# A change to a kernel

A Trainium2 kernel in raw Bass. Each change is traced through the code before it is run; then its result is given, and at the end why.

## The inputs

From the reference program:

~~~python
kernel_name = 'mk_decoder_preln_d2_seqx_r8_105e98'
~~~

The reference program's inputs, by name, type and shape:

~~~text
x: float32 [16, 128, 256]
ctx_1024: float32 [16, 128, 128]
mask_BxS2_bf1: bool [16, 128]
L0_attn_Wqkv: float32 [768, 256]
L0_attn_Wout: float32 [256, 256]
L0_xattn_Wq: float32 [256, 2048]
L0_xattn_Wk: float32 [128, 2048]
L0_xattn_Wv: float32 [128, 2048]
L0_xattn_Wo: float32 [2048, 256]
L0_xattn_gq: float32 [128]
L0_xattn_gk: float32 [128]
L0_ffn_router_weight: float32 [8, 256]
L0_ffn_sh_gate: float32 [1024, 256]
L0_ffn_sh_up: float32 [1024, 256]
L0_ffn_sh_down: float32 [256, 1024]
L0_ffn_r_gate: float32 [128, 256]
L0_ffn_r_up: float32 [128, 256]
L0_ffn_r_down: float32 [256, 128]
L1_attn_Wq: float32 [256, 256]
L1_attn_bq: float32 [256]
L1_attn_Wk: float32 [256, 64]
L1_attn_bk: float32 [64]
L1_attn_Wv: float32 [256, 64]
L1_attn_bv: float32 [64]
L1_attn_Wo: float32 [256, 256]
L1_attn_bo: float32 [256]
L1_xattn_Wq: float32 [256, 2048]
L1_xattn_Wk: float32 [128, 1024]
L1_xattn_Wv: float32 [128, 1024]
L1_xattn_Wo: float32 [2048, 256]
L1_ffn_gate_w: float32 [1024, 256]
L1_ffn_up_w: float32 [1024, 256]
L1_ffn_down_w: float32 [256, 1024]
~~~

## The kernel

This version passes the check below. Parts that the changes do not touch are left out, as marked.

~~~python
import numpy as np
import concourse.bass as bass
from concourse import mybir
from contextlib import ExitStack
F32 = mybir.dt.float32
BF16 = mybir.dt.bfloat16
F32R = mybir.dt.float32r
I32 = mybir.dt.int32
HIGH_BITS = -(1 << 12)
ALU = mybir.AluOpType
ACT = mybir.ActivationFunctionType
AX = mybir.AxisListType
P = 128
BATCHES = 16
PARTS = ((0, 0), (0, 1), (1, 0))
EMBED = 256
EC = EMBED // P
LN_EPS = 1e-5
NEG = -1e30
def nonneg(count):
    return max(count, 0) if isinstance(count, int) else count
class Chain:
    def __init__(self, engine, sem, per):
        self.engine, self.sem, self.per = engine, sem, per
# ... lines 25 to 42 left out
class Core:
    def __init__(self, nc, ctx):
# ... lines 45 to 62 left out
        self.banks = [ctx.enter_context(nc.psum_tensor(f"bank{n}", [P, 512], F32)) for n in range(8)]
# ... lines 64 to 74 left out
        self.core, self.nc, self.name, self.ctx = core, core.nc, name, ctx
        self.h = self.sbuf("h", [P, EMBED], F32)
        self.hT = self.sbuf("hT", [P, EC, P], F32)
# ... lines 78 to 86 left out
    def sbuf(self, name, shape, dtype=F32):
        return self.ctx.enter_context(self.nc.sbuf_tensor(f"{self.name}_{name}", shape, dtype))
# ... lines 89 to 92 left out
        last = [s.num for s in self.core.semaphores[1 - self.parity]]
# ... lines 94 to 129 left out
        self.core, self.batches = layer.core, batches
# ... lines 131 to 135 left out
        core, columns = self.core, slice(first, first + self.batches)
# ... lines 137 to 148 left out
        core, columns = self.core, slice(first, first + self.batches)
# ... lines 150 to 191 left out
def load_weights(sp, core, n, dram, places=None, parts=2):
# ... lines 193 to 203 left out
def batch_there(b):
    return not isinstance(b, int) or 0 <= b < BATCHES
def causal_attention(nc, core, dram, weights, next_weights, high_weights, low_weights):
# ... lines 207 to 214 left out
    with ExitStack() as ctx:
        layer = Layer(core, n, "causal", ctx)
        sem, sbuf = layer.sem, layer.sbuf
# ... lines 218 to 234 left out
        hT = [layer.hT, place(EC * P, "p (c t) -> p c t", c=EC)]
# ... lines 236 to 250 left out
        bank_h, bank_qk, bank_qkT = core.banks[5:8]
# ... lines 252 to 285 left out
        def _(pool):
# ... lines 287 to 305 left out
            def split_weights(b, s):
# ... lines 307 to 311 left out
                pool.tensor_tensor(slice_of(high_weights, b), part, slice_of(low_weights, b).bitcast(F32),
                                   ALU.subtract).then_inc(weights_split, 1)
# ... lines 314 to 625 left out
def pool_round(pool, scratch, out, step, done):
    step(pool.tensor_tensor(scratch.scaled[:, :], scratch.scaled[:, :], scratch.rounder[:, :], ALU.add))
    step(pool.tensor_tensor(scratch.scaled[:, :], scratch.scaled[:, :], scratch.rounder[:, :], ALU.subtract))
# ... lines 629 to 636 left out
def there(i):
    return not isinstance(i, int) or 0 <= i < TOTAL_GROUPS
# ... lines 639 to 650 left out
def normed_cross_attention(nc, core, dram, next_weights, high_weights, low_weights):
# ... lines 652 to 656 left out
    with ExitStack() as ctx:
        layer = Layer(core, n, "cross1", ctx)
        sem, sbuf = layer.sem, layer.sbuf
# ... lines 660 to 666 left out
        probsT = [sbuf(f"{half}_probsT", [P, PER, P], F32R) for half in ("high", "low")]
        heads = [[sbuf(f"{half}_heads{x}", [P, PER, P], F32R) for half in ("high", "low")] for x in range(2)]
        wo_split = [sbuf(f"{half}_wo", [P, HEADS, EMBED], F32R) for half in ("high", "low")]
        context = [sbuf(f"context{s}", [P, P]) for s in range(2)]
        context_halves = [[sbuf(f"{half}_context{s}", [P, P], F32R) for half in ("high", "low")] for s in range(2)]
        high = [sbuf(f"high{s}", [P, EC + 1, P], F32R) for s in range(2)]
        low = [sbuf(f"low{s}", [P, EC + 1, P], F32R) for s in range(2)]
# ... lines 674 to 702 left out
        def fused_weights(k, half):
            return wo_split[half][:, 2 * k:2 * k + 2, :].rearrange("p h n -> p (h n)")
        def loads(b, s):
            return 16 * ((b - s) // 2 + 1) if isinstance(b, int) else (b - s) * 8 + 16
# ... lines 707 to 721 left out
        def _(pool):
# ... lines 723 to 745 left out
            def low_context(b, s):
                pool.wait_ge(context_high, b + 1)
                pool.tensor_tensor(context_halves[s][1][:, :], context[s][:, :],
                                   context_halves[s][0][:, :].bitcast(F32), ALU.subtract).then_inc(context_low, 1)
            def step(t, s):
                for g in range(GROUPS):
# ... lines 752 to 762 left out
                    if isinstance(i, int) and i == -1:
# ... lines 764 to 766 left out
        def _(act):
# ... lines 768 to 770 left out
            def copy_high(b, s):
                act.wait_ge(layer.hT_filled, b + 1)
                act.wait_ge(q_filled, nonneg(GROUPS * (b - 1)))
                act.wait_ge(k_filled, nonneg(GROUPS * (b - 1)))
                act.activation(high[s][:, :, :], bank_kT[:, 0:EMBED + P].rearrange("p (c t) -> p c t", t=P),
                               ACT.Copy).then_inc(high_ready, 1)
# ... lines 777 to 813 left out
            for k in range(FUSED):
                copy_fused(k)
                if k == TURNED_AFTER:
                    copy_high(0, 0)
            act.wait_ge(small_ready, 1)
            def step(t, s):
                for g in range(GROUPS):
                    i = GROUPS * t + g
                    if g == 1 and batch_there(t + 1) and i > 0:
                        copy_high(t + 1, 1 - s)
# ... lines 824 to 840 left out
        def _(dve):
            def fused_lows(k):
                dve.wait_ge(fused_high, k + 1)
                dve.tensor_tensor(fused_weights(k, 1), fused_banks[k][:, :], fused_weights(k, 0).bitcast(F32),
                                  ALU.subtract).then_inc(fused_low, 1)
# ... lines 846 to 867 left out
            def make_low_heads(i, x):
                dve.wait_ge(heads_high, i + 1)
                dve.tensor_tensor(heads[x][1][:, :, :], four(bank_out), heads[x][0][:, :, :].bitcast(F32),
                                  ALU.subtract).then_inc(heads_low, 1)
            def make_low_probsT(i):
                dve.wait_ge(probsT_high, i + 1)
                dve.tensor_tensor(probsT[1][:, :, :], four(bank_probsT), probsT[0][:, :, :].bitcast(F32), ALU.subtract)\
# ... lines 875 to 883 left out
            def make_low(b, s):
                dve.wait_ge(high_ready, b + 1)
                dve.tensor_tensor(low[s][:, :, :], bank_kT[:, 0:EMBED + P].rearrange("p (c t) -> p c t", t=P),
                                  high[s][:, :, :].bitcast(F32), ALU.subtract).then_inc(halves_ready, 1)
            layer.dve_normalise(dve, 0)
            for k in range(FUSED):
                fused_lows(k)
                if k == TURNED_AFTER:
                    make_low(0, 0)
# ... lines 893 to 900 left out
            def step(t, s):
                for g in range(GROUPS):
# ... lines 903 to 909 left out
                    if g == 1 and batch_there(t + 1) and i > 0:
                        make_low(t + 1, 1 - s)
# ... lines 912 to 929 left out
                    if isinstance(i, int) and i == -1:
# ... lines 931 to 933 left out
        def _(pe):
            pe.wait_ge(core.weights_loaded[n], 16 * WEIGHT_PARTS)
            def turn(bank, sources, filled):
                for j, source in enumerate(sources):
                    last = pe.transpose(bank[:, j * P:(j + 1) * P], source, core.ident[:, :])
                last.then_inc(filled, 1)
            def turn_h(b, s):
                pe.wait_ge(layer.h_ready, b + 1)
                pe.wait_ge(context_loaded[s], loads(b, s))
                pe.wait_ge(kT_ready, nonneg(GROUPS * (b - 1) + 2))
                turn(bank_kT, [layer.h[:, 0:P], layer.h[:, P:2 * P], context[s][:, :]], layer.hT_filled)
            for k in range(FUSED):
# ... lines 946 to 952 left out
                if k == TURNED_AFTER:
                    turn_h(0, 0)
            def add_halves(out, s, chunks, first_column, g):
                jobs = [(c, a, b) for c in chunks for a, b in PARTS]
                for k, (c, a, b) in enumerate(jobs):
                    at = first_column + c % EC * HEADS * D + g * PER * D
                    half = (high, low)[a][s]
                    last = pe.matmul(out, half[:, c, :], split_weights[b][:, at:at + PER * D],
# ... lines 961 to 1019 left out
            def step(t, s):
                for g in range(GROUPS):
# ... lines 1022 to 1029 left out
                    if turned_h is not None:
                        turn_h(t + 1, 1 - s)
# ... lines 1032 to 1047 left out
def pair_there(p):
    return not isinstance(p, int) or 0 <= p < PAIRS
# ... lines 1050 to 1052 left out
INTER = 1024
GATE_UP_JOBS, TURNED_EARLY = 2 * EC * INTER // 512, 4
def gate_up_job(k):
    return k % (2 * EC) // EC, k % EC, k // (2 * EC)
def job_source(weights, k, i):
    w, c, half = gate_up_job(k)
    at = w * EC * INTER + (4 * half + i) * EMBED + c * P
    return weights[:, at:at + P]
def job_target(split, k):
    w, c, half = gate_up_job(k)
    at = w * EC * INTER + c * INTER + half * 512
    return split[:, at:at + 512]
def masked_cross_attention(nc, core, dram, next_weights, quantised_h, split):
# ... lines 1066 to 1068 left out
    BOTH = 2
# ... lines 1070 to 1076 left out
    with ExitStack() as ctx:
        layer = Layer(core, n, "cross4", ctx)
        sem, sbuf = layer.sem, layer.sbuf
# ... lines 1080 to 1091 left out
        wo_split = [sbuf(f"{half}_wo", [P, HEADS, EMBED], F32R) for half in ("high", "low")]
        areas = [region[:, k * JOBS * P:(k + 1) * JOBS * P] for k in range(6)]
        qT, probs, probsT = ([four(a) for a in areas[2 * k:2 * k + 2]] for k in range(3))
        heads = [[sbuf(f"{half}_heads{x}", [P, JOBS, P], F32R) for half in ("high", "low")] for x in range(2)]
        hT = [[sbuf(f"{half}_hT{s}", [P, EC, BOTH, P], F32R) for half in ("high", "low")] for s in range(2)]
# ... lines 1097 to 1109 left out
        scratch = [Scratch(layer, f"weights{k}", SLICE) for k in range(2)]
# ... lines 1111 to 1122 left out
        bank_q, bank_h, bank_scores = core.banks[0], core.banks[1], core.banks[2:4]
# ... lines 1124 to 1130 left out
        high_ready, low_ready = sem("high_ready"), sem("low_ready")
# ... lines 1132 to 1142 left out
        FUSED_BANKS = (0, 2, 3, 4, 5, 6, 7, 0, 2, 3, 4, 5, 6, 7, 4, 5)
        TURNED_AFTER = (2, 5)
        FIRST_LAID = 2
        def fused_weights(k, half):
            if k < FUSED_QK:
                c, g = k // HEADS_PER_BANK, k % HEADS_PER_BANK
                return wqk_split[half][:, c, g * 512:(g + 1) * 512]
            h = (k - FUSED_QK) * 2
            return wo_split[half][:, h:h + 2, :].rearrange("p h n -> p (h n)")
        def pair_ahead(p):
            return pair_there(p) and (not isinstance(p, int) or BOTH * p < QUANTISED_AHEAD)
        def loads(p, s):
            return 16 * ((p - s) // 2 + 1) if isinstance(p, int) else (p - s) * 8 + 16
# ... lines 1156 to 1175 left out
        def _(pool):
# ... lines 1177 to 1186 left out
            def round_h(q, part):
# ... lines 1188 to 1192 left out
                elif part == 1:
                    pool.wait_ge(h_round_chain, base + 1)
                    pool.tensor_tensor(scaled[:, :], scaled[:, :], rounder[:, :], ALU.subtract)\
# ... lines 1196 to 1223 left out
        def _(act):
# ... lines 1225 to 1230 left out
            def copy_hT(b, p, s, k):
# ... lines 1232 to 1234 left out
                act.activation(contextT[s][:, k, :], bank_h[:, EMBED:EMBED + P], ACT.Copy)
                act.activation(hT[s][0][:, :, k, :], bank_h[:, 0:EMBED].rearrange("p (c t) -> p c t", c=EC),
# ... lines 1237 to 1313 left out
        def _(dve):
# ... lines 1315 to 1317 left out
            dve.tensor_scalar(key_bias[:, :], core.mask[:, :], 1.0, -NEG, ALU.subtract, ALU.mult)\
# ... lines 1319 to 1359 left out
            def make_low_hT(b, s, k):
                dve.wait_ge(high_ready, b + 1)
                dve.tensor_tensor(hT[s][1][:, :, k, :], bank_h[:, 0:EMBED].rearrange("p (c t) -> p c t", c=EC),
                                  hT[s][0][:, :, k, :].bitcast(F32), ALU.subtract).then_inc(low_ready, 1)
            for k in range(FUSED):
                dve.wait_ge(fused_high, k + 1)
                dve.tensor_tensor(fused_weights(k, 1), core.banks[FUSED_BANKS[k]][:, :],
                                  fused_weights(k, 0).bitcast(F32), ALU.subtract).then_inc(fused_low, 1)
                if k in TURNED_AFTER:
                    make_low_hT(TURNED_AFTER.index(k), 0, TURNED_AFTER.index(k))
            def make_low_heads(i, x):
                dve.wait_ge(heads_high, i + 1)
                dve.tensor_tensor(heads[x][1][:, :, :], four(bank_out), heads[x][0][:, :, :].bitcast(F32),
                                  ALU.subtract).then_inc(heads_low, 1)
# ... lines 1374 to 1385 left out
            def scale_slice(b, k):
                if isinstance(b, int) and b == 0:
# ... lines 1388 to 1399 left out
            def make_low_late_weights():
                for k in range(TURNED_EARLY):
                    dve.wait_ge(turned_high, k + 1)
                    dve.tensor_tensor(job_target(split[1], k), core.banks[k][:, :], job_target(split[0], k).bitcast(F32),
                                      ALU.subtract).then_inc(turned_low, 1)
# ... lines 1405 to 1447 left out
        def _(pe):
            pe.wait_ge(core.weights_loaded[n], 16 * WEIGHT_PARTS)
            def fuse(k):
                if FUSED_BANKS[k] in FUSED_BANKS[:k]:
                    pe.wait_ge(fused_low, max(j for j in range(k) if FUSED_BANKS[j] == FUSED_BANKS[k]) + 1)
                bank = core.banks[FUSED_BANKS[k]]
                if k < FUSED_QK:
                    c, g = k // HEADS_PER_BANK, k % HEADS_PER_BANK
                    for j in range(HEADS_PER_BANK):
                        h = g * HEADS_PER_BANK + j
                        last = pe.matmul(bank[:, j * P:(j + 1) * P], wqT[:, h, c * P:(c + 1) * P], wkT[:, h // SHARE, :],
                                         start=True, stop=True)
                else:
                    for j in range(2):
                        h = (k - FUSED_QK) * 2 + j
                        last = pe.matmul(bank[:, j * EMBED:(j + 1) * EMBED], wvT[:, h // SHARE, :], wo[:, h, :],
                                         start=True, stop=True)
                last.then_inc(fused_filled, 1)
            def turn(bank, sources, filled):
                for j, source in enumerate(sources):
                    last = pe.transpose(bank[:, j * P:(j + 1) * P], source, core.ident[:, :])
                last.then_inc(filled, 1)
            def turn_h(b, p, s, k):
                pe.wait_ge(layer.h_ready, b + 1)
                if k == 0:
                    pe.wait_ge(keys_loaded[s], loads(p, s))
                pe.wait_ge(low_ready, nonneg(b))
                turn(bank_h, [layer.h[:, 0:P], layer.h[:, P:2 * P], keys[s][:, k, :]], layer.hT_filled)
            for k in range(FUSED):
                fuse(k)
                if k in TURNED_AFTER:
                    turn_h(TURNED_AFTER.index(k), 0, 0, TURNED_AFTER.index(k))
            def project_q(i, p, s, g):
                if i == 0:
                    pe.wait_ge(fused_low, 8)
                if g == 0:
                    pe.wait_ge(low_ready, BOTH * (p + 1))
                pe.wait_ge(qT_ready, nonneg(i))
                jobs = [(c, a, b) for c in range(EC) for a, b in PARTS]
                for j in range(PER):
                    h = g * PER + j
                    for m, (c, a, b) in enumerate(jobs):
                        last = pe.matmul(bank_q[:, j * BOTH * P:(j + 1) * BOTH * P],
                                         wqk_split[b][:, c, h * D:(h + 1) * D],
                                         hT[s][a][:, c, :, :].rearrange("p b t -> p (b t)"),
# ... lines 1493 to 1534 left out
            def turn_late_weights(jobs):
                pe.wait_ge(slice_rounded, -(-2 * EC * INTER // SLICE))
                pe.wait_ge(low_ready, BATCHES)
# ... lines 1538 to 1543 left out
            def step(t, s):
                for g in range(GROUPS):
# ... lines 1546 to 1551 left out
                    if g in (2, 5) and pair_there(t + 1) and i > 0:
                        k = (g - 2) // 3
                        turn_h(BOTH * (t + 1) + k, t + 1, 1 - s, k)
# ... lines 1555 to 1567 left out
def gated_mlp(nc, core, dram, next_weights):
    n = 2
    INTER, EXPERTS = 1024, 8
    TILES = INTER // P + 1
    QUAD = 4
# ... lines 1573 to 1578 left out
    with ExitStack() as ctx:
        layer = Layer(core, n, "mlp", ctx)
        sem, sbuf = layer.sem, layer.sbuf
        region = core.region[n % 2]
        split_weights = [sbuf(f"{name}_weights", [P, ROUTER_AT], F32R) for name in ("high", "low")]
# ... lines 1584 to 1587 left out
        hT = [sbuf(f"{name}_hT", [P, EC, QUAD * P], F32R) for name in ("high", "low")]
# ... lines 1589 to 1591 left out
        halves = [[sbuf(f"{name}_inner{s}", [P, QUAD * P], F32R) for name in ("high", "low")] for s in range(2)]
# ... lines 1593 to 1595 left out
        gap, ratio, both, share, weight_half = (sbuf(f"router{k}", [P, QUAD]) for k in range(5))
        bank_h, bank_y = core.banks[0:2], core.banks[6:8]
        bank_gate, bank_up = [core.banks[2], core.banks[4]], [core.banks[3], core.banks[5]]
        weights_high, weights_low = sem("weights_high"), sem("weights_low")
        high_ready, low_ready = sem("high_ready"), sem("low_ready")
# ... lines 1601 to 1609 left out
        def of_tile(weights, k):
            return weights[:, k * PER_TILE:(k + 1) * PER_TILE]
# ... lines 1612 to 1625 left out
        def _(pool):
            def low_inner(i):
                pool.wait_ge(inner_high, i + 1)
                pool.wait_ge(tile_down, downs(i - 2))
                pool.tensor_tensor(halves[i % 2][1][:, :], inner[i % 2][:, :],
                                   halves[i % 2][0][:, :].bitcast(F32), ALU.subtract).then_inc(inner_low, 1)
# ... lines 1632 to 1645 left out
        def _(act):
# ... lines 1647 to 1652 left out
            def high_h(q):
                for c in range(EC):
                    act.wait_ge(layer.hT_filled, EC * q + c + 1)
                    act.wait_ge(tile_filled, TILES * q)
                    act.activation(hT[0][:, c, :], bank_h[c][:, :], ACT.Copy).then_inc(high_ready, 1)
# ... lines 1658 to 1670 left out
            def copy_strips(q):
                act.wait_ge(strips_filled, q + 1)
                act.wait_ge(logits_filled, q)
                act.activation(strip_logits[:, :], bank_h[0][0:STRIP, :], ACT.Copy).then_inc(strips_copied, 1)
# ... lines 1675 to 1691 left out
        def _(dve):
            share_step = Chain(dve, share_chain, 3)
            tail_step = Chain(dve, layer.tail_chain, STATISTICS_STEPS)
            def low_weights(k):
                dve.wait_ge(weights_high, k + 1)
                dve.tensor_tensor(of_tile(split_weights[1], k), of_tile(region, k),
                                  of_tile(split_weights[0], k).bitcast(F32), ALU.subtract).then_inc(weights_low, 1)
            def normalise(q, j):
# ... lines 1700 to 1703 left out
                dve.tensor_scalar(h[:, j, :], core.batch_x(b), core.column(core.mean, b), core.column(core.rstd, b),
                                  ALU.subtract, ALU.mult).then_inc(layer.h_ready, 1)
            def low_h(q):
                for c in range(EC):
                    dve.wait_ge(high_ready, EC * q + c + 1)
                    dve.tensor_tensor(hT[1][:, c, :], bank_h[c][:, :], hT[0][:, c, :].bitcast(F32), ALU.subtract)\
                       .then_inc(low_ready, 1)
# ... lines 1711 to 1720 left out
            def best_two(q):
                dve.wait_ge(logits_filled, q + 1)
                dve.wait_ge(gap_ready, q)
                for j in range(QUAD):
                    last = dve.max(top[:, j, :], bank_h[1][:, j * EXPERTS:(j + 1) * EXPERTS])
# ... lines 1726 to 1728 left out
                dve.tensor_tensor(gap[:, :].unsqueeze(2), top[:, :, 1:2], top[:, :, 0:1], ALU.subtract)\
# ... lines 1730 to 1738 left out
            def add_routed(q):
                dve.wait_ge(tile_down, downs(TILES * q))
                dve.wait_ge(layer.x_updated, QUAD * q)
                for j in range(QUAD):
                    dve.scalar_tensor_tensor(x_routed[:, j, :], y_of(bank_h, j), weight_half[:, j:j + 1],
# ... lines 1744 to 1769 left out
            dve.tensor_tensor(router_side(1), router, router_side(0).bitcast(F32), ALU.subtract)
# ... lines 1771 to 1798 left out
        def _(pe):
            def turn_h(q):
                pe.wait_ge(routed_added, QUAD * q)
                for c in range(EC):
                    for j in range(QUAD):
                        pe.wait_ge(layer.h_ready, QUAD * q + j + 1)
                        last = pe.transpose(bank_h[c][:, j * P:(j + 1) * P], h[:, j, c * P:(c + 1) * P],
                                            core.ident[:, :])
                    last.then_inc(layer.hT_filled, 1)
            def route_strips(q):
                pe.wait_ge(low_ready, EC * (q + 1))
# ... lines 1810 to 1812 left out
                jobs = [(half, c) for half in range(2) for c in range(EC)]
                for m, (half, c) in enumerate(jobs):
                    last = pe.matmul(bank_h[0][0:STRIP, :], router_sides[:, c, :], hT[half][:, c, :],
                                     start=(m == 0), stop=(m == len(jobs) - 1))
                last.then_inc(strips_filled, 1)
            def add_strips(q):
# ... lines 1819 to 1821 left out
                for j in range(QUAD):
                    last = pe.matmul(bank_h[1][:, j * EXPERTS:(j + 1) * EXPERTS], strip_logits[:, j * P:(j + 1) * P],
                                     strips_to_experts[:, :], start=True, stop=True)
                last.then_inc(logits_filled, 1)
            def gate_and_up(i, k):
# ... lines 1827 to 1830 left out
                for which, bank in enumerate((bank_gate[i % 2], bank_up[i % 2])):
                    for m, (c, a, b) in enumerate(jobs):
                        at = k * PER_TILE + (which * EC + c) * P
                        last = pe.matmul(bank[:, :], split_weights[b][:, at:at + P], hT[a][:, c, :],
                                         start=(m == 0), stop=(m == len(jobs) - 1))
                last.then_inc(tile_filled, 1)
            def down(q, k):
# ... lines 1838 to 1844 left out
                for j in range(QUAD):
                    for m, (a, b) in enumerate(PARTS):
# ... lines 1847 to 1850 left out
                        last = pe.matmul(y_of(bank_h if k == 0 else bank_y, j),
# ... lines 1852 to 1855 left out
            turn_h(0)
            for q in range(QUADS):
# ... lines 1858 to 1866 left out
                if q + 1 < QUADS:
                    turn_h(q + 1)
# ... lines 1869 to 1871 left out
def grouped_attention(nc, core, dram, next_weights):
# ... lines 1873 to 1881 left out
    with ExitStack() as ctx:
        layer = Layer(core, n, "grouped", ctx)
        sem, sbuf = layer.sem, layer.sbuf
# ... lines 1885 to 1941 left out
        def _(pool):
# ... lines 1943 to 1968 left out
            def step(t, s):
# ... lines 1970 to 1978 left out
                if isinstance(t, int) and t == -1:
# ... lines 1980 to 1982 left out
        def _(act):
# ... lines 1984 to 2025 left out
            def copy_hT(b):
                act.wait_ge(layer.hT_filled, b + 1)
                act.wait_ge(v_filled, nonneg(b))
                act.activation(layer.hT[:, :, :], bank_misc[:, 0:EMBED].rearrange("p (c t) -> p c t", c=EC),
# ... lines 2030 to 2045 left out
            def step(t, s):
# ... lines 2047 to 2049 left out
                if batch_there(t + 2) and not (isinstance(t, int) and t == -2):
# ... lines 2051 to 2066 left out
                if isinstance(t, int) and t == -2:
# ... lines 2068 to 2076 left out
                if isinstance(t, int) and t == 1:
# ... lines 2078 to 2080 left out
        def _(dve):
            heads_step = Chain(dve, heads_chain, 1)
            tail_step = Chain(dve, layer.tail_chain, STATISTICS_STEPS)
            def row_maxima(b, s, c, pair):
                dve.wait_ge(scores_filled, GROUPS * b + SLOTS * c + 2 * pair + 2)
                if isinstance(b, int) and b == 0 and c == 0 and pair == 0:
# ... lines 2087 to 2126 left out
            def step(t, s):
# ... lines 2128 to 2143 left out
                if isinstance(t, int) and t == -1:
                    left.dve(dve, LEFT_BY_QUAD)
                if isinstance(t, int) and t == 1:
# ... lines 2147 to 2150 left out
        def _(pe):
# ... lines 2152 to 2192 left out
            def weigh_values(b, s, c):
                pe.wait_ge(probs_ready, GROUPS * b + SLOTS * (c + 1))
                if c == 0:
                    if isinstance(b, int) and b == 0:
# ... lines 2197 to 2203 left out
            def project(wt, first_column):
                for m in range(EC):
                    for c in range(EC):
                        last = pe.matmul(bank_misc[:, first_column + m * P:first_column + (m + 1) * P],
                                         wt[:, c, m * P:(m + 1) * P], layer.hT[:, c, :],
                                         start=(c == 0), stop=(c == EC - 1))
                return last
            def project_keys_and_queries(b):
                pe.wait_ge(layer.hT_ready, b + 1)
                pe.wait_ge(headsT_ready, nonneg(b - 2))
                project(wk, 0)
                project(wq, EMBED).then_inc(q_filled, 1)
            def project_values(b):
                out = bank_misc[:, EMBED:EMBED + GROUPS * D]
                for c in range(EC):
                    last = pe.matmul(out, layer.hT[:, c, :], wv[:, c, :], start=(c == 0), stop=(c == EC - 1))
# ... lines 2220 to 2225 left out
            def turn_h(b):
                pe.wait_ge(layer.h_ready, b + 1)
                for c in range(EC):
                    last = pe.transpose(bank_misc[:, c * P:(c + 1) * P], layer.h[:, c * P:(c + 1) * P],
                                        core.ident[:, :])
                last.then_inc(layer.hT_filled, 1)
# ... lines 2232 to 2244 left out
            def step(t, s):
# ... lines 2246 to 2271 left out
                if batch_there(t + 2):
                    turn_h(t + 2)
                if isinstance(t, int) and t == -2:
# ... lines 2275 to 2283 left out
def mx_mlp(nc, core, dram, out, quantised_h, split):
    n = 5
    TILES = INTER // P
    HALVES = INTER // 512
    WEIGHT_JOBS = 3 * EC * INTER // 512
    SCALE_STEPS = 5
    VERY_LAST, PIECES = BATCHES - 1, 2
    PIECE = INTER // HALVES // PIECES
    TILES_A_PIECE = PIECE // P
    with ExitStack() as ctx:
        layer = Layer(core, n, "mx", ctx)
        sem, sbuf = layer.sem, layer.sbuf
        raw = core.region[n % 2]
# ... lines 2297 to 2303 stand in the diff
        normed_ready = sem("normed_ready")
        shift = sbuf("shift", [P, BATCHES])
        silu = [sbuf(f"silu{j}", [P, 512]) for j in range(HALVES)]
        inner_q = [sbuf(f"inner_q{s}", [P, INTER]) for s in range(2)]
        last_innerT = sbuf("last_innerT", [P, TILES, P])
        innerT = [sbuf(f"{half}_innerT", [P, TILES, P], F32R) for half in ("high", "low")]
        down_split = [sbuf(f"{half}_down", [P, TILES, EMBED], F32R) for half in ("high", "low")]
        result = [sbuf(f"result{s}", [P, EMBED]) for s in range(2)]
        bank_h, bank_turn, bank_y = core.banks[0], core.banks[5:7], core.banks[7]
        bank_gate, bank_up = [core.banks[1], core.banks[3]], [core.banks[2], core.banks[4]]
        weight_banks = [core.banks[k] for k in (5, 6, 7, 3)]
        last_banks = [bank_turn[1], bank_h]
# ... lines 2316 to 2318 left out
        weights_filled, weights_ready, weights_low = sem("weights_filled"), sem("weights_ready"), sem("weights_low")
        shift_ready, high_ready, low_ready = sem("shift_ready"), sem("high_ready"), sem("low_ready")
        half_filled, silu_ready, inner_ready = sem("half_filled"), sem("silu_ready"), sem("inner_ready")
# ... lines 2322 to 2329 left out
        def late(t):
            return QUANTISED_AHEAD + t - 2 if isinstance(t, int) and 2 <= t < 2 + BATCHES - QUANTISED_AHEAD else None
# ... lines 2332 to 2350 left out
        def _(pool):
            inner_step = Chain(pool, round_chain, 2 * HALVES)
# ... lines 2353 to 2357 left out
            def round_inner(b, s):
                inner_step.start(b)
                pool.wait_ge(innerT_filled, nonneg(HALVES * (b - 1)))
                for j in range(HALVES if b != VERY_LAST else HALVES - 1):
                    pool.wait_ge(inner_scaled, HALVES * b + j + 1)
# ... lines 2363 to 2371 left out
        def _(act):
# ... lines 2373 to 2377 left out
            def fetch_h(b):
                if isinstance(b, int) and b >= QUANTISED_AHEAD:
# ... lines 2380 to 2382 left out
            def turned_to_sbuf(jobs):
                for k in jobs:
                    act.wait_ge(weights_filled, k - TURNED_EARLY + 1)
                    if k < GATE_UP_JOBS:
                        act.activation(job_target(split[0], k), weight_banks[k - TURNED_EARLY][:, :], ACT.Copy)\
                           .then_inc(weights_ready, 1)
                    else:
                        m = 2 * (k - GATE_UP_JOBS)
                        act.activation(w_down[:, m:m + 2, :].rearrange("p i n -> p (i n)"), bank_turn[k % 2][:, :],
                                       ACT.Copy).then_inc(weights_ready, 1)
            def copy_high_down():
                act.wait_ge(weights_ready, WEIGHT_JOBS - TURNED_EARLY)
                for m in range(0, TILES, 2):
                    act.activation(down_split[0][:, m:m + 2, :], w_down[:, m:m + 2, :], ACT.Copy).then_inc(down_high, 1)
            def silu_of_gate(i, j):
                act.wait_ge(half_filled, i + 1)
                act.wait_ge(inner_ready, nonneg(i - HALVES + 1))
                act.activation(silu[j][:, :], bank_gate[j][:, :], ACT.Silu).then_inc(silu_ready, 1)
            def copy_innerT(b, j):
                act.wait_ge(innerT_filled, HALVES * b + j + 1)
                act.wait_ge(layer.y_filled, nonneg(b))
# ... lines 2404 to 2413 stand in the diff
                first = TILES // HALVES + TILES_A_PIECE * k
                act.activation(last_innerT[:, first:first + TILES_A_PIECE, :],
                               last_banks[k][:, 0:PIECE].rearrange("p (i t) -> p i t", t=P),
                               ACT.Copy).then_inc(last_copied, 1)
            fetch_h(0)
            def step(t, s):
                if isinstance(t, int) and t == 1:
                    turned_to_sbuf(range(TURNED_EARLY, GATE_UP_JOBS))
                for j in range(HALVES):
                    if batch_there(t - 1):
# ... lines 2424 to 2436 stand in the diff
                    fetch_h(t + 1)
                if isinstance(t, int) and t == 1:
                    copy_high_down()
            batches(act, step)
        @block.vector
        def _(dve):
            inner_step = Chain(dve, scale_chain, SCALE_STEPS * HALVES)
# ... lines 2444 to 2454 left out
            def scale_inner(i, j):
                dve.wait_ge(inner_rounded, nonneg(i - HALVES + 1))
                dve_scale(dve, core, bank_gate[j][:, :], scratch[j], inner_step, inner_scaled)
            def round_last_half():
                dve.wait_ge(inner_scaled, HALVES * BATCHES)
                dve.wait_ge(innerT_filled, HALVES * (VERY_LAST - 1))
                for k in range(PIECES):
                    part = slice(k * PIECE, (k + 1) * PIECE)
                    blocks = slice(k * PIECE // BLOCK, (k + 1) * PIECE // BLOCK)
                    scaled, rounder = scratch[1].scaled[:, part], scratch[1].rounder[:, part]
                    dve.tensor_tensor(scaled, scaled, rounder, ALU.add).then_inc(last_chain, 1)
                    dve.wait_ge(last_chain, 2 * k + 1)
                    dve.tensor_tensor(scaled, scaled, rounder, ALU.subtract).then_inc(last_chain, 1)
                    dve.wait_ge(last_chain, 2 * k + 2)
                    dve.tensor_tensor(inner_q[VERY_LAST % 2][:, 512 + k * PIECE:512 + (k + 1) * PIECE]
                                      .rearrange("p (b k) -> p b k", k=BLOCK),
# ... lines 2471 to 2480 stand in the diff
                dve.tensor_tensor(result[s][:, :], bank_y[:, 0:EMBED], core.batch_x(b), ALU.add)\
                   .then_inc(result_ready, 1)
            left.dve(dve, LEFT_BY_PAIR)
            def make_low_weights():
                for k in range(TURNED_EARLY, GATE_UP_JOBS):
                    dve.wait_ge(weights_ready, k - TURNED_EARLY + 1)
                    dve.tensor_tensor(job_target(split[1], k), weight_banks[k - TURNED_EARLY][:, :],
                                      job_target(split[0], k).bitcast(F32), ALU.subtract).then_inc(weights_low, 1)
            def make_low_down():
                for k in range(WEIGHT_JOBS - GATE_UP_JOBS):
                    dve.wait_ge(down_high, k + 1)
                    dve.tensor_tensor(down_split[1][:, 2 * k:2 * k + 2, :].rearrange("p i n -> p (i n)"),
                                      w_down[:, 2 * k:2 * k + 2, :].rearrange("p i n -> p (i n)"),
                                      down_split[0][:, 2 * k:2 * k + 2, :].rearrange("p i n -> p (i n)").bitcast(F32),
                                      ALU.subtract).then_inc(down_low, 1)
            def make_low_innerT(b, j):
                dve.wait_ge(innerT_ready, HALVES * b + j + 1)
                dve.tensor_tensor(innerT[1][:, 4 * j:4 * j + 4, :], bank_turn[j].rearrange("p (i t) -> p i t", i=4),
                                  innerT[0][:, 4 * j:4 * j + 4, :].bitcast(F32), ALU.subtract).then_inc(innerT_low, 1)
            def step(t, s):
                if isinstance(t, int) and t == 1:
                    make_low_weights()
                    dve.wait_ge(left.rstd_ready, 1)
                    dve.scalar_tensor_tensor(shift[:, LEFT_BY_PAIR:], core.mean[:, LEFT_BY_PAIR:], -1.0,
                                             core.rstd[:, LEFT_BY_PAIR:], ALU.mult, ALU.mult).then_inc(shift_ready, 1)
                if late(t) is not None:
                    scale_h(late(t))
                if batch_there(t - 1):
                    inner_step.start(t - 1)
# ... lines 2510 to 2529 stand in the diff
                    make_low_down()
            batches(dve, step)
        @block.tensor
        def _(pe):
            def turn_weights(jobs):
                for k in jobs:
                    for i in range(4):
                        last = pe.transpose(weight_banks[k - TURNED_EARLY][:, i * P:(i + 1) * P], job_source(raw, k, i),
                                            core.ident[:, :])
                    last.then_inc(weights_filled, 1)
            def turn_down(jobs):
                for k in jobs:
                    pe.wait_ge(weights_ready, k - TURNED_EARLY - 1)
                    for i in range(4):
                        tile, c = 2 * (k - GATE_UP_JOBS) + i // EC, i % EC
                        at = 2 * EC * INTER + c * INTER + tile * P
# ... lines 2546 to 2558 stand in the diff
                pe.wait_ge(inner_rounded, HALVES * b + j + 1)
                pe.wait_ge(innerT_low, nonneg(HALVES * (b - 1) + j + 1))
                for m in range(4 * j, 4 * j + 4):
                    last = pe.transpose(bank_turn[j][:, m % 4 * P:(m % 4 + 1) * P], inner_q[s][:, m * P:(m + 1) * P],
                                        core.ident[:, :])
                last.then_inc(innerT_filled, 1)
            def turn_h(b):
                pe.wait_ge(low_ready, nonneg(b))
                pe.wait_ge(layer.h_ready, b + 1)
                for c in range(EC):
                    last = pe.transpose(bank_h[:, c * P:(c + 1) * P], layer.h[:, c * P:(c + 1) * P], core.ident[:, :])
                last.then_inc(layer.hT_filled, 1)
            def down(b):
                pe.wait_ge(result_ready, nonneg(b))
                for m in range(TILES):
                    if m % 4 == 0:
                        pe.wait_ge(innerT_low, HALVES * b + m // 4 + 1)
# ... lines 2576 to 2585 left out
            def last_batch(s):
                half = TILES // HALVES
                def tiles_of(k):
                    return range(half + TILES_A_PIECE * k, half + TILES_A_PIECE * (k + 1))
                def turn_piece(k):
                    pe.wait_ge(last_rounded, k + 1)
                    pe.wait_ge(innerT_low, HALVES * VERY_LAST)
# ... lines 2593 to 2598 left out
                pe.wait_ge(innerT_ready, HALVES * VERY_LAST + 1)
                down_tiles(range(half // 2))
                turn_piece(0)
                down_tiles(range(half // 2, half))
# ... lines 2603 to 2606 left out
                last.then_inc(layer.y_filled, 1)
            def step(t, s):
                if t - 2 == VERY_LAST:
                    down(t - 3)
                    last_batch(s)
                    return
                for j in range(HALVES):
# ... lines 2614 to 2630 stand in the diff
def evens_first(a):
    return a.reshape(*a.shape[:-1], -1, 8, 2).swapaxes(-1, -2).reshape(a.shape)
def rotary_tables(tokens, head_dim):
    f32 = np.float32
    inverse = f32(1.0) / f32(10000.0) ** (np.arange(0, head_dim, 2, dtype=f32) / f32(head_dim))
    angles = np.outer(np.arange(tokens, dtype=f32), inverse)
    angles = np.concatenate([angles, angles], axis=-1).astype(f32)
# ... lines 2638 to 2682 left out
def build(nc, core_inputs, out):
    with ExitStack() as ctx:
        core = Core(nc, ctx)
        weights = [core_inputs[f"weights_{n}"] for n in range(6) if f"weights_{n}" in core_inputs]
        setup(nc, core, core_inputs["x"], core_inputs["identity"], weights, core_inputs)
        with nc.sbuf_tensor("high_weights", [P, SPLIT_COLUMNS], F32R) as high_weights, \
                nc.sbuf_tensor("low_weights", [P, SPLIT_COLUMNS], F32R) as low_weights, \
                nc.sbuf_tensor("weights_odd_values", [P, 6144], F32) as core.region_of_values:
            with nc.sbuf_tensor("weights_odd_early", [P, 6144], F32) as core.region[1]:
                causal_attention(nc, core, core_inputs, weights[0], weights[1], high_weights, low_weights)
            normed_cross_attention(nc, core, core_inputs, weights[2], high_weights, low_weights)
        with nc.sbuf_tensor("weights_odd_late", [P, 6144], F32) as core.region[1]:
            gated_mlp(nc, core, core_inputs, weights[3])
            grouped_attention(nc, core, core_inputs, weights[4])
            with nc.sbuf_tensor("quantised_h", [P, BATCHES * EMBED], F32) as quantised_h, \
# ... lines 2698 to 2700 left out
                masked_cross_attention(nc, core, core_inputs, weights[5], quantised_h, split)
# ... lines 2702 to 2726 left out
~~~

## The check

Each version is built for the chip and then run in the instruction-level simulator with its race detector on. The run must end, and the outputs must be finite and agree with the reference within bounds. A version can fail by a data race, a semaphore race, a deadlock, NaN or inf, wrong values, a read of memory that it has not written, or a refusal by the build. The simulator fills memory that was never written with NaN and refuses most reads of bytes that still belong to an earlier tile.

## Change 1, to the kernel above

~~~diff
--- before.py
+++ after.py
@@ -2297,7 +2297,7 @@
         w_down = core.region[1 - n % 2][:, 0:EC * INTER].rearrange("p (i n) -> p i n", i=TILES)
         w_gate, w_up = ([w[:, k * EC * INTER:(k + 1) * EC * INTER].rearrange("p (c n) -> p c n", c=EC) for w in split]
                         for k in range(2))
-        hT = [sbuf(f"{name}_hT", [P, EC, P], F32R) for name in ("high", "low")]
+        hT = [[sbuf(f"{half}_hT{s}", [P, EC, P], F32R) for half in ("high", "low")] for s in range(2)]
         scratch = [Scratch(layer, f"inner{j}", INTER // HALVES) for j in range(HALVES)]
         scratch_h = Scratch(layer, "h", EMBED)
         normed = sbuf("normed", [P, EMBED])
@@ -2404,10 +2404,10 @@
                 place = last_innerT if b == VERY_LAST else innerT[0]
                 act.activation(place[:, 4 * j:4 * j + 4, :], bank_turn[j].rearrange("p (i t) -> p i t", i=4),
                                ACT.Copy).then_inc(innerT_ready, 1)
-            def copy_high(b):
+            def copy_high(b, s):
                 act.wait_ge(layer.hT_filled, b + 1)
-                act.wait_ge(half_filled, nonneg(HALVES * b))
-                act.activation(hT[0][:, :, :], bank_h[:, 0:EMBED].rearrange("p (c t) -> p c t", c=EC), ACT.Copy)\
+                act.wait_ge(half_filled, nonneg(HALVES * (b - 1)))
+                act.activation(hT[s][0][:, :, :], bank_h[:, 0:EMBED].rearrange("p (c t) -> p c t", c=EC), ACT.Copy)\
                    .then_inc(high_ready, 1)
             def copy_last_piece(k):
                 act.wait_ge(last_turned, k + 1)
@@ -2424,13 +2424,16 @@
                         silu_of_gate(HALVES * (t - 1) + j, j)
                     if batch_there(t - 2) and (t - 2, j) != (VERY_LAST, 1):
                         copy_innerT(t - 2, j)
+                    if j == 0 and batch_there(t) and not (isinstance(t, int) and t == 0):
+                        copy_high(t, s)
                 if t - 2 == VERY_LAST:
                     for k in range(PIECES):
                         copy_last_piece(k)
                 if isinstance(t, int) and t == 1:
                     turned_to_sbuf(range(GATE_UP_JOBS, WEIGHT_JOBS))
-                if batch_there(t):
-                    copy_high(t)
+                if isinstance(t, int) and t in (0, BATCHES):
+                    if batch_there(t):
+                        copy_high(t, s)
                 if late(t + 1) is not None:
                     normalise(late(t + 1))
                 if batch_there(t + 1):
@@ -2471,10 +2474,10 @@
                                       scaled.rearrange("p (b k) -> p b k", k=BLOCK),
                                       scratch[1].scale[:, blocks].unsqueeze(2)
                                       .to_broadcast([P, PIECE // BLOCK, BLOCK]), ALU.mult).then_inc(last_rounded, 1)
-            def make_low(b):
+            def make_low(b, s):
                 dve.wait_ge(high_ready, b + 1)
-                dve.tensor_tensor(hT[1][:, :, :], bank_h[:, 0:EMBED].rearrange("p (c t) -> p c t", c=EC),
-                                  hT[0][:, :, :].bitcast(F32), ALU.subtract).then_inc(low_ready, 1)
+                dve.tensor_tensor(hT[s][1][:, :, :], bank_h[:, 0:EMBED].rearrange("p (c t) -> p c t", c=EC),
+                                  hT[s][0][:, :, :].bitcast(F32), ALU.subtract).then_inc(low_ready, 1)
             def add_to_x(b, s):
                 dve.wait_ge(layer.y_filled, b + 1)
                 dve.wait_ge(stored[s], nonneg(16 * (b // 2) if isinstance(b, int) else (b - s) * 8))
@@ -2510,20 +2513,20 @@
                     for j in range(HALVES):
                         i = HALVES * (t - 1) + j
                         gate(i, j)
-                        if j == 1 and batch_there(t):
-                            make_low(t)
                         if j == 1 and batch_there(t - 2):
                             make_low_innerT(t - 2, j)
                         scale_inner(i, j)
                         if j == 0 and batch_there(t - 2):
                             make_low_innerT(t - 2, j)
+                        if j == 0 and batch_there(t):
+                            make_low(t, s)
                         if j == 0 and batch_there(t - 3):
                             add_to_x(t - 3, 1 - s)
                     if t - 1 == VERY_LAST:
                         add_to_x(t - 2, s)
                         round_last_half()
                 elif batch_there(t):
-                    make_low(t)
+                    make_low(t, s)
                 if t - 3 == VERY_LAST:
                     add_to_x(t - 3, 1 - s)
                 if isinstance(t, int) and t == 1:
@@ -2546,13 +2549,13 @@
                         last = pe.transpose(bank_turn[k % 2][:, i * P:(i + 1) * P], raw[:, at:at + P], core.ident[:, :])
                     last.then_inc(weights_filled, 1)
             turn_weights((4, 5))
-            def project(b, j):
+            def project(b, s, j):
                 pe.wait_ge(low_ready, b + 1)
                 pe.wait_ge(scale_chain, nonneg(SCALE_STEPS * (HALVES * (b - 1) + j) + 4))
                 jobs = [(c, x, y) for c in range(EC) for x, y in PARTS]
                 for bank, weights in ((bank_gate[j], w_gate), (bank_up[j], w_up)):
                     for m, (c, x, y) in enumerate(jobs):
-                        last = pe.matmul(bank[:, :], hT[x][:, c, :], weights[y][:, c, j * 512:(j + 1) * 512],
+                        last = pe.matmul(bank[:, :], hT[s][x][:, c, :], weights[y][:, c, j * 512:(j + 1) * 512],
                                          start=(m == 0), stop=(m == len(jobs) - 1))
                 last.then_inc(half_filled, 1)
             def turn_inner(b, s, j):
@@ -2614,17 +2617,17 @@
                     if isinstance(t, int) and t == 1 and j == 1:
                         pe.wait_ge(weights_low, GATE_UP_JOBS - TURNED_EARLY)
                     if batch_there(t - 1):
-                        project(t - 1, j)
+                        project(t - 1, 1 - s, j)
                     if j == 0 and batch_there(t - 3) and t - 3 != VERY_LAST:
                         if isinstance(t, int) and t == 3:
                             pe.wait_ge(down_low, WEIGHT_JOBS - GATE_UP_JOBS)
                         down(t - 3)
                     if batch_there(t - 2):
                         turn_inner(t - 2, s, j)
+                    if j == 0 and batch_there(t):
+                        turn_h(t)
                 if isinstance(t, int) and t == 1:
                     turn_down(range(GATE_UP_JOBS, WEIGHT_JOBS))
-                if batch_there(t):
-                    turn_h(t)
                 if isinstance(t, int) and t == 0:
                     turn_weights((6, 7))
             batches(pe, step)
~~~

### Trace

1. Hunks in order.
 - Allocation: `hT` becomes two slots of (high, low), each `[P, EC, P]` F32R. That adds 2 x 1 KiB per partition.
 - ACT `copy_high(b, s)`: writes `hT[s][0]` from `bank_h`. Its `half_filled` wait drops from `HALVES * b` to `HALVES * (b - 1)`.
 - ACT `step`: `copy_high(t, s)` moves into the j == 0 part for t >= 1 and stays late for t = 0. It now precedes `turned_to_sbuf(range(GATE_UP_JOBS, WEIGHT_JOBS))` at t = 1.
 - DVE `make_low(b, s)`: writes `hT[s][1]`.
 - DVE `step`: `make_low` moves from j == 1 to j == 0, after `make_low_innerT`.
 - PE `project(b, s, j)`: reads `hT[s]`.
 - PE `step`: `turn_h(t)` moves to the end of j == 0, ahead of project j = 1 and ahead of `turn_down`.

2. Slot parity. `inner_q[VERY_LAST % 2]` is read as `inner_q[s]` by `turn_inner(t - 2, s, j)`, so s is t % 2. `copy_high(t, s)` and `make_low(t, s)` fill slot t % 2. `project(t - 1, 1 - s, j)` reads slot (t - 1) % 2. At t = 1 this is slot 0 for batch 0, and at t = 16 it is slot 1 for batch 15. The names match, and each slot is written before project reads it through `pe.wait_ge(low_ready, b + 1)`.

3. Is the weaker `half_filled` wait enough? `copy_high(t)` overwrites batch t - 2. `half_filled` rises by two per batch, so 2(t - 1) means batches 0 to t - 2 are projected. For t = 1 it is 0, an unused slot; for t = 2 it is 2; for t = 15 it is 28. `make_low` writes the low half only after `high_ready >= t + 1`, which follows that same wait. The slots are safe.

4. Bank 0 (`bank_h`). `turn_h(t)` waits `low_ready >= t`, so `make_low(t - 1)` has read the bank, and `copy_high(t - 1)` was before it. `copy_high(t)` waits `hT_filled >= t + 1`. In `last_batch` the bank is reused after `project(15)` waited for `low_ready >= 16` on the same PE queue. No conflict arises here.

5. Do the moves close a cycle? Take a middle trip t = 8.
 - PE j = 0: `project(7)` needs `low_ready` 8, made in DVE step 7. `down(5)` needs `result_ready` 5, from `add_to_x(4)` in DVE step 7. `turn_inner(6, 0)` needs `inner_rounded` 13. `turn_h(8)` needs `low_ready` 8 and `h_ready` 9, whose fetch stands at the end of ACT step 7.
 - ACT: `silu(7, 0)`, `copy_innerT(6, 0)` with `y_filled` 6 from `down(5)`, then `copy_high(8)`.
 - DVE: gate, scale, `make_low_innerT(6, 0)`, `make_low(8)`, `add_to_x(5)`.
 - Every wait points at work earlier in that order, and j = 1 then uses the same scheme. At t = 0 ACT takes the late branch, PE turns batch 0 in j == 0, and DVE takes `elif batch_there(t)`. At t = 16 none of the three has a batch to turn. No deadlock shows in the printed lines.

6. First trips and the shared banks. At t = 1 PE now runs project(0, j = 0), `turn_h(1)`, the `weights_low` wait, project(0, j = 1), then `turn_down(range(8, 12))`. Those jobs write `bank_turn[k % 2]`: jobs 8 and 10 in bank 5, jobs 9 and 11 in bank 6. ACT reads them in `turned_to_sbuf(range(8, 12))`, raising `weights_ready` to 5, 6, 7, 8. The guards inside `turn_down` are `weights_ready >= k - 5`, that is 3, 4, 5, 6. After job 11 PE therefore knows only that job 9 has been read; ACT's read of job 10 from bank 5 (value 7) is not yet covered.

7. The next PE write to bank 5 is `turn_inner(0, 0, 0)` at t = 2. What orders it after ACT's read of job 10?
 - It waits `inner_rounded >= 1` and `innerT_low >= nonneg(-1) = 0`.
 - Ahead of it, `project(1, 1, 0)` waits `low_ready >= 2` and `scale_chain >= 4`. `down` is not reached until t = 3, and `turn_h(2)`, with its `h_ready` wait, now follows `turn_inner` j = 0.

8. In the old order `low_ready >= 2` was the guard. `make_low(1)` waited for `copy_high(1)`, which stood on ACT after `turned_to_sbuf(range(8, 12))`. The Trainium skill gives ScalarE a strict FIFO queue, so that completion covered the reads of jobs 8 to 11. Now `copy_high(1, 1)` runs in j == 0, before `silu_of_gate(1, 1)` and before those reads, so `low_ready` can reach 2 with jobs 10 and 11 still unread.

9. Does another path close it? `inner_rounded >= 1` comes from Pool on `inner_scaled`, scaled by DVE in step 1 from `silu(0, 0)`. Even if Pool took both halves first, `silu(0, 1)` also precedes the down copies on ACT. `scale_chain` 4 has the same origin. `make_low_down`, which does wait for the copies through `down_high`, is at the end of DVE step 1, after these signals. Parts of `round_inner` and `batches` are left out; no printed line restores the edge.

10. Job 11 in bank 6: `turn_inner(0, 1, 1)` follows `turn_h(2)`, whose `h_ready >= 3` comes from `fetch_h(2)`, at the end of ACT step 1. Its body is left out, but that path probably covers bank 6. Bank 5 has no such path.

11. Can the conflict be real? PE writes bank 5 on all partitions while ACT may still read `bank_turn[0][:, :]`. The Trainium skill says TensorE and ScalarE must not touch one bank and quadrant at once, and that software must order them. The projections in between make an actual overlap unlikely, so job 10's data probably survives, yet nothing orders the two accesses.

12. Forecast: slot parity, `half_filled` counts and the wait graph hold. The moved `copy_high(1)` removes the transitive guard for ACT's read of job 10 in bank 5 against `turn_inner(0, 0, 0)`. The race detector should report an unordered PSUM read and write at t = 1 to 2, ahead of any value error.

Verdict before the run: it fails with a data race (chance of passing: 10 in 100).

### Result

The version failed with a data race.

~~~text
PsumBankConflict: PSUM bank conflict (core 0): PE WRITE(bank5) and the earlier Activation READ(bank5) both use PSUM bank 5, partitions 0-31, and nothing orders them: the earlier instruction is Activation instruction #2004 and engine PE is only synchronized with Activation instructions through #2003.
Prior Instruction I-22965 : ACT Activation wait:S[layer_odd_15]>=7 out=[dt.float32@weights_even_set+1024:[[10240, 128], [1, 512]]] in=[dt.float32@bank5_set:[[512, 128], [1, 512]], 0, 1, 0] func=ActivationFunctionType.Copy  update:S[layer_odd_16]++1
Current Instruction I-24015 :  PE Matmult wait:S[layer_odd_26]>=0 out=[dt.float32@bank5_set:[[512, 128], [1, 128]]] in=[dt.float32@ident_set:[[128, 128], [1, 128]], dt.float32@mx_inner_q0_set:[[1024, 128], [1, 128]]] start_tensor_calc=True stop_tensor_calc=True is_transpose=True tile_size=(128, 128) tile_position=(0, 0) 
~~~

## Trying a fix

Steps 6 to 8 found it. Activation #2004 waits for `weights_filled` 7, so it is job 10's read of bank 5; PE is synchronized only through #2003, job 9. The moved `copy_high(1, 1)` set it off. PE needs `weights_ready` 8, which also covers job 11 in bank 6.

~~~diff
--- before.py
+++ after.py
@@ -2629,4 +2629,5 @@
                 if isinstance(t, int) and t == 1:
                     turn_down(range(GATE_UP_JOBS, WEIGHT_JOBS))
+                    pe.wait_ge(weights_ready, WEIGHT_JOBS - TURNED_EARLY)
                 if isinstance(t, int) and t == 0:
                     turn_weights((6, 7))
~~~

`WEIGHT_JOBS - TURNED_EARLY` is 12 - 4 = 8, the value after ACT's read of job 11, so every later PE write to banks 5 and 6 follows the copies. The risk is a deadlock, but ACT's path to those copies needs `half_filled` 2, `hT_filled` 2 and `weights_filled` 8, all signalled by PE before this wait. A second lost ordering through a left-out line remains possible; the printed slots and counts show none. Chance of passing: 88 in 100.

The patched version passed the check.

The run confirms that the missing order was the fault and that the added wait closes no cycle; the patched version was not run on a chip. The patch cures the fault and keeps both slots and all moves. It gives up letting `project(1, 1, 0)` run beside the last down copies, which the wait could allow if it stood just before `turn_inner` at t = 2. Bank 6's share of the wait was not tested alone.

## Why change 1 failed

The Trainium skill's page on PSUM gives the rule: the hardware does not arbitrate TensorE against ScalarE in one bank and quadrant, so software must order them; a real overlap on a chip would raise an error and could give wrong data. Before the change, `project(1, j = 0)` waited for `low_ready >= 2`, and the `copy_high(1)` behind that count stood after the down copies on ACT's queue.

The trace in hindsight. Steps 6 to 8 decided it, and they hold: the guards of `turn_down` stop one count short of job 10's read, and the moved `copy_high(1, 1)` no longer stands behind it. One detail is false: step 10 writes `turn_inner(0, 1, 1)`, but at t = 2 s is 0, so the call is `turn_inner(0, 0, 1)`; the bank it names, 6, is right and the argument does not change. Step 7's "now follows" should not be read as a change, since `turn_h(2)` stood after that transpose before too.

Step 9 leaned on left-out parts of `round_inner` and `batches`; the message settles that no hidden edge covers job 10. Step 10's "probably covers bank 6" is a guess over the left-out body of `fetch_h`. The message does not name that pair, and the wait for 8 covers job 11 in any case. Whether the accesses would overlap on a chip, which step 11 calls unlikely, was not run. The parity, slot and deadlock checks of steps 2 to 5 agree with the pass of the patched version, which keeps those moves.

To carry over. When an instruction that raises a semaphore is moved earlier on an in-order engine queue, list the accesses that used to stand before it and check whether another engine relied on that semaphore to know they were done before its own conflicting access, in PSUM to the same bank and quadrant.
